# A change to a kernel

A Trainium2 kernel in raw Bass. Each change is traced through the code before it is run; then its result is given, and at the end why.

## The reference

~~~python
import numpy as np
import jax
import jax.numpy as jnp
def _softmax(x, axis=-1):
    return jax.nn.softmax(x, axis=axis)
def _gelu(x):
    return jax.nn.gelu(x, approximate=True)
def _silu(x):
    return jax.nn.silu(x)
def _sigmoid(x):
    return jax.nn.sigmoid(x)
def _layernorm(x, axis=-1, eps=1e-05):
    m = jnp.mean(x, axis=axis, keepdims=True)
    v = jnp.var(x, axis=axis, keepdims=True)
    return (x - m) / jnp.sqrt(v + eps)
def _scatter_add(tgt, idx, src, axis=0):
    return tgt.at[idx].add(src)
def _segment_sum(src, seg, n):
    return jax.ops.segment_sum(src, seg, n)
kernel_name = 'mk_adaln_d1_jaxref_r8_dbde34'
def setup_inputs(seed: int=0):
    np.random.seed(seed)
    _w = jnp.asarray
    def _L0_attn_setup():
        import jax, jax.numpy as jnp
        import numpy as np
        D_MODEL = 128
        NUM_HEADS = 16
        D_K = D_MODEL // NUM_HEADS
        ROPE_THETA = 10000.0
        def _apply_rope(t):
            S, dk = (t.shape[-2], t.shape[-1])
            inv_freq = 1.0 / ROPE_THETA ** (jnp.arange(0, dk, 2) / dk)
            angles = jnp.outer(jnp.arange(S), inv_freq)
            cos = jnp.repeat(jnp.cos(angles), 2, axis=-1).astype(t.dtype)
            sin = jnp.repeat(jnp.sin(angles), 2, axis=-1).astype(t.dtype)
            t_even = t[..., 0::2]
            t_odd = t[..., 1::2]
            t_rot = jnp.stack([-t_odd, t_even], axis=-1).reshape(t.shape)
            return t * cos + t_rot * sin
        key = jax.random.key(seed)
        kx, kq, kk, kv, ko = jax.random.split(key, 5)
        B, S = (4, 256)
        std = (2.0 / (D_MODEL + D_MODEL)) ** 0.5
        def w(k):
            return jax.random.truncated_normal(k, -3.0, 3.0, (D_MODEL, D_MODEL), jnp.float32) * std
        return {'x': jax.random.normal(kx, (B, S, D_MODEL), jnp.float32), 'Wq': w(kq), 'Wk': w(kk), 'Wv': w(kv), 'Wo': w(ko)}
    _L0_attn_in = _L0_attn_setup()
    def _L0_ffn_setup():
        import jax, jax.numpy as jnp
        import numpy as np
        B, S, D, T = (4, 512, 128, 8)
        key = jax.random.key(seed)
        k1, k2, k3, k4 = jax.random.split(key, 4)
        x = jax.random.normal(k1, (B, S, D), dtype=jnp.float32)
        tile_sigs = jax.random.normal(k2, (T, D), dtype=jnp.float32)
        bound = 1.0 / np.sqrt(D)
        W = jax.random.uniform(k3, (T, D, D), minval=-bound, maxval=bound, dtype=jnp.float32)
        b = jax.random.uniform(k4, (T, D), minval=-bound, maxval=bound, dtype=jnp.float32)
        return {'x': x, 'tile_sigs': tile_sigs, 'W': W, 'b': b}
    _L0_ffn_in = _L0_ffn_setup()
    _L0_c = _w((lambda *s: np.random.randn(*s).astype(np.float32) * 0.05)(2, 128))
    _L0_wmod = _w((lambda *s: np.random.randn(*s).astype(np.float32) * 0.05)(128, 6 * 128) * 128 ** (-0.5))
    _d = {'L0_attn_x': _L0_attn_in['x'], 'L0_attn_Wq': _L0_attn_in['Wq'], 'L0_attn_Wk': _L0_attn_in['Wk'], 'L0_attn_Wv': _L0_attn_in['Wv'], 'L0_attn_Wo': _L0_attn_in['Wo'], 'L0_ffn_tile_sigs': _L0_ffn_in['tile_sigs'], 'L0_ffn_W': _L0_ffn_in['W'], 'L0_ffn_b': _L0_ffn_in['b'], 'L0_c': _L0_c, 'L0_wmod': _L0_wmod}
    _x0 = _d['L0_attn_x']
    _d['L0_attn_x'] = jax.random.normal(jax.random.fold_in(jax.random.key(seed), 1), (2, 1024, 128), dtype=_x0.dtype)
    del _x0
    return _d
def reference(L0_attn_x, L0_attn_Wq, L0_attn_Wk, L0_attn_Wv, L0_attn_Wo, L0_ffn_tile_sigs, L0_ffn_W, L0_ffn_b, L0_c, L0_wmod):
    def _L0_attn_ref(x, Wq, Wk, Wv, Wo):
        import jax, jax.numpy as jnp
        import numpy as np
        D_MODEL = 128
        NUM_HEADS = 16
        D_K = D_MODEL // NUM_HEADS
        ROPE_THETA = 10000.0
        def _apply_rope(t):
            S, dk = (t.shape[-2], t.shape[-1])
            inv_freq = 1.0 / ROPE_THETA ** (jnp.arange(0, dk, 2) / dk)
            angles = jnp.outer(jnp.arange(S), inv_freq)
            cos = jnp.repeat(jnp.cos(angles), 2, axis=-1).astype(t.dtype)
            sin = jnp.repeat(jnp.sin(angles), 2, axis=-1).astype(t.dtype)
            t_even = t[..., 0::2]
            t_odd = t[..., 1::2]
            t_rot = jnp.stack([-t_odd, t_even], axis=-1).reshape(t.shape)
            return t * cos + t_rot * sin
        B, S, D = x.shape
        H, dk = (NUM_HEADS, D_K)
        q = jnp.einsum('bsi,io->bso', x, Wq).reshape(B, S, H, dk).swapaxes(1, 2)
        k = jnp.einsum('bsi,io->bso', x, Wk).reshape(B, S, H, dk).swapaxes(1, 2)
        v = jnp.einsum('bsi,io->bso', x, Wv).reshape(B, S, H, dk).swapaxes(1, 2)
        q = _apply_rope(q)
        k = _apply_rope(k)
        scores = jnp.einsum('bhqd,bhkd->bhqk', q, k) / dk ** 0.5
        causal = jnp.tril(jnp.ones((S, S), dtype=bool))
        scores = jnp.where(causal, scores, -jnp.inf)
        attn = jax.nn.softmax(scores, axis=-1)
        out = jnp.einsum('bhqk,bhkd->bhqd', attn, v)
        out = out.swapaxes(1, 2).reshape(B, S, D)
        return jnp.einsum('bsi,io->bso', out, Wo)
    def _L0_ffn_ref(x, tile_sigs, W, b):
        import jax, jax.numpy as jnp
        import numpy as np
        B, S, D, T = (4, 512, 128, 8)
        scores = jnp.einsum('bsd,td->bst', x, jnp.sign(tile_sigs))
        idx = jnp.argmax(scores, axis=-1)
        all_out = jnp.einsum('bsd,tde->bste', x, W) + b[None, None]
        out = jnp.take_along_axis(all_out, idx[:, :, None, None], axis=2)
        return out[:, :, 0, :]
    x = L0_attn_x
    mod = (_silu(L0_c) @ L0_wmod).reshape(L0_c.shape[0], 6, 1, -1)
    sa, ca, ga, sb, cb, gb = (mod[:, 0], mod[:, 1], mod[:, 2], mod[:, 3], mod[:, 4], mod[:, 5])
    ga = (2 * (ga >= 0) - 1) * jnp.maximum(jnp.abs(ga), 0.25)
    gb = (2 * (gb >= 0) - 1) * jnp.maximum(jnp.abs(gb), 0.25)
    h = _layernorm(x, axis=-1) * (1 + ca) + sa
    x = x + ga * _L0_attn_ref(h, L0_attn_Wq, L0_attn_Wk, L0_attn_Wv, L0_attn_Wo)
    h = _layernorm(x, axis=-1) * (1 + cb) + sb
    x = x + gb * _L0_ffn_ref(h, L0_ffn_tile_sigs, L0_ffn_W, L0_ffn_b)
    return x
_drawn_inputs = setup_inputs
def setup_inputs(seed=0):
    import zlib
    import numpy as np
    out = dict(_drawn_inputs(seed))
    spreads = {}
    factors = {'L0_ffn_b': 4.694}
    for name, (base, spread) in spreads.items():
        noise = np.random.default_rng([zlib.crc32(name.encode()), seed]).standard_normal(out[name].shape)
        drawn = base * np.exp(spread * noise) if base else spread * noise
        out[name] = jnp.asarray(drawn.astype(out[name].dtype))
    for name, factor in factors.items():
        out[name] = (out[name] * factor).astype(out[name].dtype)
    return out
~~~

## The kernel

This version passes the check below. Parts that the changes do not touch are left out, as marked.

~~~python
from contextlib import ExitStack
import numpy as np
import concourse.bass as bass
from concourse import mybir
F32 = mybir.dt.float32
BF16 = mybir.dt.bfloat16
ALU = mybir.AluOpType
ACT = mybir.ActivationFunctionType
AX_X = mybir.AxisListType.X
P = 128
BATCH, SEQ, D = 2, 1024, 128
HEADS = 16
DK = D // HEADS
EXPERTS = 8
TILES = SEQ // P
CHUNK = 512
CT = CHUNK // P
GH = 4
GROUPS = BATCH * HEADS // GH
GPB = HEADS // GH
SCALE = float(DK) ** -0.5
EPS = 1e-5
COMBOS = 6
TAKEN_BY = ((slice(0, 3), slice(3, 6, 2), slice(4, 5)), (slice(2, 5), slice(0, 6, 5), slice(1, 2)))
SROWS = COMBOS * DK
ZROWS = 96
MROW = ZROWS
VW = 32
NEG = -1.0e30
def max_items():
    hi = [("diag", h, (i,)) for i in (4, 6) for h in (0, 1)]
    hi += [("wide", h, (6, 4)) for h in (0, 1)] + [("wide", h, (7, 5)) for h in (0, 1)]
    hi += [("two", h, (5, 4, 7, 4)) for h in (0, 1)]
    hi += [("full", h, (i, pr)) for i in range(4, 8) for pr in (0, 1) for h in (0, 1)]
    lo = [("diag", h, (i,)) for i in (0, 2) for h in (0, 1)]
    lo += [("wide", h, (2, 0)) for h in (0, 1)] + [("wide", h, (3, 1)) for h in (0, 1)]
    lo += [("two", h, (1, 0, 3, 0)) for h in (0, 1)]
    return hi, lo
HI, LO = max_items()
ITEMS = HI + LO
NI, NHI = len(ITEMS), len(HI)
STEPS = [(1, j) for j in range(8)] + [(0, j) for j in range(4)]
NS = len(STEPS)
PRING = 3
RING = 3
SLOTS = []
for _k in range(NS):
    SLOTS += [(_k, 0), (_k, 1)] + {1: ["max_low"], 3: ["sums_low"], 9: ["max_high"], 11: ["sums_high"]}.get(_k, [])
assert len(SLOTS) % 2 == 0 and NI % RING == 0
SHARE = [(1, 1, 1, 1), (0, 1, 1, 1), (0, 1, 2, 1), (0, 1, 2, 1), (0, 1, 2, 1), (0, 1, 1, 1), (0, 1, 1, 0), (0, 1, 1, 0),
         (0, 1, 1, 1), (0, 1, 1, 1), (0, 1, 1, 0), (0, 1, 1, 0)]
assert sum(map(sum, SHARE)) == NI and NS % PRING == 0
NORM_AT = sum(map(sum, SHARE[:4]))
LAG = 2
def held_by(engine, always, count, *waits):
    counts = [(s, n if isinstance(n, int) else engine.to_reg(n)) for s, n in waits]
    engine.wait_ge(always, count)
    for s, n in counts:
        engine.wait_ge(s, n)
def rope_tables():
    inv = (1.0 / np.float32(10000.0) ** (np.arange(0, DK, 2, dtype=np.float32) / np.float32(DK))).astype(np.float32)
    ang = np.outer(np.arange(SEQ, dtype=np.float32), inv).astype(np.float32)
    cos = np.repeat(np.cos(ang), 2, axis=-1)
    sin = np.repeat(np.sin(ang), 2, axis=-1)
    sin[:, 0::2] *= -1.0
    both = np.stack([cos, sin]).astype(np.float32).reshape(2, TILES, P, DK)
    return np.ascontiguousarray(both.transpose(2, 0, 1, 3))
def adaln_block_kernel(nc, x, wq, wk, wv, wo, sigs, w_ffn, b_ffn, cond, wmod, rope, out):
    x_t = x.rearrange("b (t p) d -> p (b t) d", p=P)
    out_t = out.rearrange("b (t p) d -> p (b t) d", p=P)
    parts_dram = nc.dram_tensor("parts_dram", (2, GROUPS * GH, DK, COMBOS, SEQ), BF16).ap()
    with ExitStack() as ctx:
        def sb(name, shape, dt=F32):
            return ctx.enter_context(nc.sbuf_tensor(name, shape, dt))
        def psum(name, shape):
            return ctx.enter_context(nc.psum_tensor(name, shape, F32))
        def sem(name):
            return ctx.enter_context(nc.semaphore(name))
        st = psum("st", [P, 4, CHUNK])
        ring = psum("ring", [P, RING, CHUNK])
        pv = psum("pv", [P, CHUNK])
        ident = sb("ident", [P, P])
        ident_bf = sb("ident_bf", [P, P], BF16)
# ... lines 84 to 161 left out
        xh_ready, xt_full, ht_ready = sem("xh_ready"), sem("xt_full"), sem("ht_ready")
        qk_full, v_full, v_read, rot_ready, roped_ready = sem("qk_full"), sem("v_full"), sem("v_read"), sem("rot_ready"), sem("roped_ready")
        qkt_full, part1, res1, part2, part3 = sem("qkt_full"), sem("part1"), sem("res1"), sem("part2"), sem("part3")
        parts_out = [sem(f"parts_out{c}") for c in range(4)]
        kq_in = [[sem(f"kq_in{p}{h}") for h in range(2)] for p in range(2)]
        m_in = [[sem(f"m_in{p}{h}") for h in range(2)] for p in range(2)]
        s_full, s_free = sem("s_full"), sem("s_free")
        rmax_ready, msplit, mparts_ready = sem("rmax_ready"), sem("msplit"), sem("mparts_ready")
        mtp_full, mt_ready = sem("mtp_full"), sem("mt_ready")
        st_full, p_ready, masked, pv_done, vg_ready = sem("st_full"), sem("p_ready"), sem("masked"), sem("pv_done"), sem("vg_ready")
        u_ready, ut_full, rden_done, att_ready = sem("u_ready"), sem("ut_full"), sem("rden_done"), sem("att_ready")
        at_full, at_ready, wo_full, x2_ready = sem("at_full"), sem("at_ready"), sem("wo_full"), sem("x2_ready")
        stats2, aggr2, var2, rstd2, xh2_ready = sem("stats2"), sem("aggr2"), sem("var2"), sem("rstd2"), sem("xh2_ready")
        xt2_full, h2t_ready, sc_full, route, oh_ready = sem("xt2_full"), sem("h2t_ready"), sem("sc_full"), sem("route"), sem("oh_ready")
        oht_full, oht_ready, bias_full = sem("oht_full"), sem("oht_ready"), sem("bias_full")
        x2b_ready, y_full, acc_step, scaled_done = sem("x2b_ready"), sem("y_full"), sem("acc_step"), sem("scaled_done")
        pool_sum, fin_pool, out_done = sem("pool_sum"), sem("fin_pool"), sem("out_done")
        gates_ready = sem("gates_ready")
        y_banks = [st[:, 0, :], st[:, 1, :], st[:, 3, :], ring[:, 2, :], pv[:], st[:, 2, :]]
        def first_bank(what):
            return 2 * (SLOTS.index(what) % 2)
        def max_bank(hl):
            b = first_bank("max_high" if hl else "max_low")
            return st[0:GH * 3 * CT, b, 0:64].bitcast(BF16)
        def sums_bank(c):
            return st[:, first_bank("sums_high" if c else "sums_low"), :]
        def y_tile(n):
            return 2 * (n % 2) + (n // 2) % 2, n // 4
        def qk_bank(c, ten):
            return ring[:, ten, :] if c < 3 else st[:, ten, :]
        block = ctx.enter_context(nc.Block())
        @block.sync
        def _(sp):
            def load_x(c):
                sp.dma_start(x_sb[:, CT * c:CT * c + CT, :], x_t[:, CT * c:CT * c + CT, :]).then_inc(x_in[c], 16)
            load_x(0)
            sp.dma_start(small[32:32 + EXPERTS, :], sigs).then_inc(small_in, 16)
            for n, w in enumerate((wq, wk, wv)):
                sp.dma_start(wqkv[:, D * n:D * n + D], w).then_inc(wqkv_in, 16)
            load_x(1)
            sp.dma_start(rope_sb[:], rope).then_inc(rope_in, 16)
            load_x(2)
            load_x(3)
            sp.dma_start(wo_sb[:], wo).then_inc(late_in, 16)
            sp.dma_start(wffn[:], w_ffn.rearrange("t d e -> d t e")).then_inc(late_in, 16)
# ... lines 207 to 209 left out
            def store_parts(c):
                b = c // 2
                for part in range(3):
                    for ten in range(2):
                        sp.wait_ge((part1, part2, part3)[part], 2 * c + ten + 1)
                        dst = parts_dram[ten, HEADS * b:HEADS * b + HEADS, :, TAKEN_BY[ten][part], CHUNK * (c % 2):CHUNK * (c % 2) + CHUNK]
                        src = parts[:, c % 2, ten, part, :].rearrange("p (o t) -> p o t", o=1)
                        sp.dma_start(dst.rearrange("h d c t -> (h d) c t"),
                                     src.broadcast_to([P, (3, 2, 1)[part], CHUNK])).then_inc(parts_out[c], 16)
            def load_stacks(a, par, hl):
                lo = CHUNK * hl
                for ten, stack in ((0, qs[par]), (1, ks[par])):
                    src = parts_dram[ten, bass.ds(GH * (2 * a + par), GH), :, :, lo:lo + CHUNK]
                    sp.dma_start(stack[0:SROWS, hl, :, :], src.rearrange("h d c t -> (d c) h t")).then_inc(kq_in[par][hl], 16)
            def load_maxima(a, par, hl):
                sp.wait_ge(mt_ready, 2 * (2 * a + par) + (1 if hl else 2))
                sp.dma_start(qs[par][MROW:MROW + 3, hl, :, :], mt[par][hl][:]).then_inc(m_in[par][hl], 16)
            for c in range(2):
# ... lines 228 to 237 left out
            for c in range(2, 4):
                sp.wait_ge(parts_out[c], 16 * 6)
            def group(a, par, loads, more):
                u = 2 * a + par
                load_maxima(a, par, 0)
                if loads:
                    held_by(sp, x_in[0], 16, (st_full, 2 * NS * u + 16))
                    load_stacks(a + 1, par, 1)
                if more:
                    load_maxima(a + par, 1 - par, 1)
                if loads:
                    held_by(sp, x_in[0], 16, (st_full, 2 * NS * (u + 1)))
                    load_stacks(a + 1, par, 0)
# ... lines 251 to 257 left out
            for e in range(4):
                sp.wait_ge(acc_step, 16 * (e + 1) if e < 3 else 80)
                if e < 3:
                    sp.wait_ge(fin_pool, e + 1)
# ... lines 262 to 264 left out
        def _(pe):
            pe.wait_ge(const_done, 1)
            pe.wait_ge(small_in, 32)
            pe.transpose(ring[:, 0, 0:BATCH], small[0:BATCH, :], ident[0:BATCH, 0:BATCH])
            pe.transpose(st[:, 0, 0:EXPERTS], small[32:32 + EXPERTS, :], ident[32:32 + EXPERTS, 32:32 + EXPERTS]).then_inc(small_full, 1)
            def modulation():
                pe.wait_ge(dve_c, 8)
# ... lines 272 to 280 left out
            def x_transposes(c):
                pe.wait_ge(xh_ready, c + 1)
                pe.wait_ge(ht_ready, c)
                for t in range(CT):
                    last = pe.transpose(ring[:, 2, P * t:P * t + P], xh[:, t, :], ident[:])
                last.then_inc(xt_full, 1)
            def projections(c):
# ... lines 288 to 298 left out
                for t in range(CT):
                    last = pe.matmul(pv[:, P * t:P * t + P], ht[:, P * t:P * t + P], wqkv[:, 2 * D:3 * D], start=True, stop=True)
                last.then_inc(v_full, 1)
            def qk_transposes(c):
# ... lines 303 to 321 left out
            def max_item(a, par, n):
                kind, half, what = ITEMS[n]
                q, k = qs[par], ks[par]
                if n == 0:
                    pe.wait_ge(kq_in[par][1], 32 * (a + 1))
                if n == NHI - 16:
                    pe.wait_ge(kq_in[par][0], 32 * (a + 1))
                pe.wait_ge(s_free, NI * (2 * a + par) + n + 1)
                bank = ring[:, n % RING, :]
                def mm(col, pair, i, j, w, start=True, stop=True):
                    return pe.matmul(bank[:, col:col + P * w], q[0:ZROWS, i // CT, 2 * pair + half, P * (i % CT):P * (i % CT) + P],
                                     k[0:ZROWS, j // CT, 2 * pair + half, P * (j % CT):P * (j % CT + w)], start=start, stop=stop)
                if kind == "diag":
                    pe.matmul(bank, ident_bf[:], causal_bf[:].rearrange("p m k -> p (m k)"), start=True, stop=False)
                for pair in range(2):
                    if kind == "diag":
                        for m in range(2):
                            last = mm(P * (2 * m + pair), pair, what[0] + m, what[0] + m, 1, start=False, stop=(pair == 1 and m == 1))
                    elif kind == "wide":
                        last = mm(2 * P * pair, pair, what[0], what[1], 2)
                    elif kind == "two":
                        for m in range(2):
                            last = mm(P * (2 * m + pair), pair, what[2 * m], what[2 * m + 1], 1)
                    elif what[1] == pair:
                        last = mm(0, pair, what[0], 0, 4)
                last.then_inc(s_full, 1)
            def slot_free(u, what, first, more):
                p = SLOTS.index(what) - 2
                while p >= 0 and SLOTS[p] == ("sums_low" if first else None if more else "max_high"):
                    p -= 2
                if p < 0:
                    if first:
                        return mt_ready, 1
                    return (att_ready, 2 * u - 1) if p == -1 else (p_ready, 2 * NS * u + 2)
                if SLOTS[p] == "max_low":
                    return mt_ready, 2 * u + 2
                if SLOTS[p] == "sums_low":
                    return att_ready, 2 * u
                if SLOTS[p] == "max_high":
                    return mt_ready, 2 * u + 3
                k, pair = SLOTS[p]
                return p_ready, 2 * NS * u + 2 * k + pair + 3
            def max_transpose(a, par, hl, *slot_wait):
                held_by(pe, const_done, 1, (mparts_ready, 2 * (2 * a + par) + (1 if hl else 2)), *slot_wait)
                pe.transpose(max_bank(hl), msp[hl][:].rearrange("p k s i -> p (k s i)"), ident_bf[:]).then_inc(mtp_full, 1)
            def score_unit(a, par, k, pair, first, more):
                c, j = STEPS[k]
                u = 2 * a + par
                if k == 0 and pair == 0:
                    pe.wait_ge(m_in[par][1], 16 * (a + 1))
                if k == 8 and pair == 0:
                    pe.wait_ge(m_in[par][0], 16 * (a + 1))
                pe.wait_ge(*slot_free(u, (k, pair), first, more))
                off = max(0, P * j - CHUNK * c)
                for half in range(2):
                    slot = 2 * pair + half
                    last = pe.matmul(st[:, first_bank((k, pair)) + half, off:CHUNK], ks[par][:, j // CT, slot, P * (j % CT):P * (j % CT) + P],
                                     qs[par][:, c, slot, off:CHUNK], start=True, stop=True)
                last.then_inc(st_full, 1)
            def weighted_sum(a, par, k):
                c, j = STEPS[k]
                u = 2 * a + par
                off = max(0, P * j - CHUNK * c)
                if k == 0:
                    pe.wait_ge(vg_ready, u + 1)
                if j == 0:
                    pe.wait_ge(u_ready, 2 * u + (1 - c))
                if P * j >= CHUNK * c:
                    pe.wait_ge(masked, 8 * u + (k - 4) + 1)
                pe.wait_ge(p_ready, 2 * NS * u + 2 * k + 2 + 2)
                for s in range(GH):
                    last = pe.matmul(pv[VW * s:VW * s + VW, off:CHUNK], vg[par][:, j, s, :], prob[k % PRING][:, s, off:CHUNK],
                                     start=(j == 0), stop=(j == (7 if c else 3)))
                last.then_inc(pv_done, 1)
            def sum_transposes(u, c):
                pe.wait_ge(u_ready, 2 * u + (2 - c))
                for t in range(CT):
                    last = pe.transpose(sums_bank(c)[:, P * t:P * t + P], uo[c][:, P * t:P * t + P], ident[:])
                last.then_inc(ut_full, 1)
            def out_transposes(e):
                if e == 0:
                    pe.wait_ge(s_free, RING + NI * GROUPS)
                pe.wait_ge(att_ready, 8 if e < 2 else 16)
                pe.wait_ge(h2t_ready, e)
                for t in range(CT):
                    last = pe.transpose(ring[:, 0, P * t:P * t + P], att[:, CT * (e % 2) + t, GPB * (e // 2):GPB * (e // 2) + GPB, :].rearrange("p g e -> p (g e)"), ident[:])
                last.then_inc(at_full, 1)
            def out_projection(e):
                pe.wait_ge(at_ready, e + 1)
                pe.wait_ge(gates_ready, 1)
                pe.wait_ge(oh_ready, e)
                for t in range(CT):
                    last = pe.matmul(ring[:, 1, P * t:P * t + P], att_t[:, P * t:P * t + P], wo_g[:, e // 2, :], start=True, stop=True)
                last.then_inc(wo_full, 1)
            def norm_transposes(e):
                pe.wait_ge(xh2_ready, e + 1)
                if e:
                    pe.wait_ge(oht_ready, e)
                for t in range(CT):
                    last = pe.transpose(ring[:, 0, P * t:P * t + P], xh[:, t, :], ident[:])
                last.then_inc(xt2_full, 1)
            def routing_scores(e):
                pe.wait_ge(h2t_ready, e + 1)
                pe.wait_ge(x2b_ready, e)
                for t in range(CT):
                    last = pe.matmul(ring[:, 1, EXPERTS * t:EXPERTS * (t + 1)], h2t[e][:, P * t:P * t + P], sign_t[:], start=True, stop=True)
                last.then_inc(sc_full, 1)
            def choice_transpose(e):
                pe.wait_ge(oh_ready, e + 1)
                if e < 3:
                    pe.wait_ge(at_ready, e + 2)
                pe.transpose(ring[:, 0, 0:P], onehot[e][:].rearrange("p t e -> p (t e)"), ident[:]).then_inc(oht_full, 1)
            def chosen_bias(e):
                pe.wait_ge(oht_ready, e + 1)
                if e < 3:
                    pe.wait_ge(x2_ready, e + 2)
                pe.matmul(ring[:, 1, :], onehot_t[:], bias_g[:, e // 2, :, :].rearrange("p t e -> p (t e)"), start=True, stop=True).then_inc(bias_full, 1)
            def experts(e, *which):
                for n in which:
                    t, half = y_tile(n)
                    m = 8 * e + n
                    if m >= len(y_banks):
                        before = m - len(y_banks)
                        if before >= 24:
                            pe.wait_ge(acc_step, 48 + 8 * ((before - 24) // 2 + 1))
                        elif n % 2:
                            pe.wait_ge(scaled_done, 4 * (before // 2 + 1))
                        else:
                            pe.wait_ge(acc_step, 16 * (before // 8) + 8 * ((before % 8) // 4 + 1))
                    pe.matmul(y_banks[m % len(y_banks)], h2t[e][:, P * t:P * t + P],
                              wffn_g[:, e // 2, 4 * half:4 * half + 4, :].rearrange("p t e -> p (t e)"), start=True, stop=True).then_inc(y_full, 1)
            def group(a, par, first, more):
                u = 2 * a + par
                na, npar = a + par, 1 - par
                n = 0
                def items(count):
                    nonlocal n
                    for _ in range(count if more else 0):
                        max_item(na, npar, n)
                        n += 1
                for k in range(NS):
                    items(SHARE[k][0])
                    score_unit(a, par, k, 0, first, more)
                    items(SHARE[k][1])
                    if k >= LAG:
                        weighted_sum(a, par, k - LAG)
                    elif not first:
                        weighted_sum(a + par - 1, 1 - par, NS + k - LAG)
                    items(SHARE[k][2])
                    score_unit(a, par, k, 1, first, more)
                    items(SHARE[k][3])
                    if k == 1:
                        max_transpose(a, par, 0, slot_free(u, "max_low", first, more))
                    if k == 3 and not first:
                        pe.wait_ge(*slot_free(u, "sums_low", first, more))
                        sum_transposes(u - 1, 0)
                    if k == 9 and more:
                        max_transpose(na, npar, 1, slot_free(u, "max_high", first, more))
                    if k == 11:
                        pe.wait_ge(*slot_free(u, "sums_high", first, more))
                        sum_transposes(u, 1)
                    if not more:
                        if k == 1:
                            out_transposes(0)
                        if k == 3:
                            out_projection(0)
                        if k == 6:
                            norm_transposes(0)
                        if k == 7:
                            out_transposes(1)
                        if k == 8:
                            routing_scores(0)
                        if k == 9:
                            out_projection(1)
                        if k == 10:
                            choice_transpose(0)
                        if k == 11:
                            chosen_bias(0)
            pe.sem_inc(pv_done, PRING)
# ... lines 501 to 503 left out
            for n in range(NI):
                if n == 2:
                    qk_transposes(3)
                if n == NHI + 6:
                    pe.wait_ge(res1, 8)
                    pe.wait_ge(rot_ready, 8)
                    pe.wait_ge(v_read, 4)
                    max_transpose(0, 0, 1)
                max_item(0, 0, n)
            group(0, 0, True, True)
# ... lines 514 to 516 left out
            group(3, 1, False, False)
            for k in range(NS - LAG, NS):
                weighted_sum(3, 1, k)
            experts(0, 0, 1)
            pe.wait_ge(att_ready, 15)
            sum_transposes(7, 0)
            for e in range(1, 5):
                experts(e - 1, *((0, 1, 2) if e > 1 else (2,)))
                if e < 4:
                    norm_transposes(e)
                experts(e - 1, 3)
                if e == 1:
                    pe.wait_ge(u_ready, 16)
                    pe.wait_ge(att_ready, 16)
                if e < 3:
                    out_transposes(e + 1)
# ... lines 533 to 544 left out
        def _(act):
# ... lines 546 to 552 left out
            def normed(c):
                b = c // 2
                act.wait_ge(xt_full, c + 1)
                if c:
                    act.wait_ge(v_full, c)
                nc.scalar.activation(ht[:], ring[:, 2, :], ACT.Identity, bias=mod_t[:, 0, b:b + 1], scale=mod_t[:, 1, b:b + 1]).then_inc(ht_ready, 1)
            def copy_v(c):
                b = c // 2
                act.wait_ge(v_full, c + 1)
                nc.scalar.copy(v_tok[:, GPB * b:GPB * b + GPB, CT * (c % 2):CT * (c % 2) + CT, :].rearrange("p g t e -> p t g e"),
                               pv[:].rearrange("p (t g e) -> p t g e", t=CT, g=GPB)).then_inc(v_read, 1)
            def first_parts(c):
                for ten in range(2):
                    act.wait_ge(qkt_full, 2 * c + ten + 1)
                    if c >= 2:
                        act.wait_ge(parts_out[c - 2], 16 * 6)
                    nc.scalar.copy(parts[:, c % 2, ten, 0, :], qk_bank(c, ten)).then_inc(part1, 1)
            def second_parts(c):
                for ten in range(2):
                    act.wait_ge(res1, 2 * c + ten + 1)
                    nc.scalar.copy(parts[:, c % 2, ten, 1, :], resid[:, ten, :]).then_inc(part2, 1)
# ... lines 574 to 576 left out
            for c in range(4):
# ... lines 578 to 581 left out
                if c < 2:
                    copy_v(c + 2)
            def copy_max(a, par, hl):
                u = 2 * a + par
                act.wait_ge(mtp_full, 2 * u + (1 if hl else 2))
                act.wait_ge(m_in[par][hl], 16 * a)
                nc.scalar.copy(mt[par][hl][:], max_bank(hl)).then_inc(mt_ready, 1)
            def probabilities(a, par, k, pair):
                c, j = STEPS[k]
                u = 2 * a + par
                off = max(0, P * j - CHUNK * c)
                unit = 2 * k + pair
                if pair == 0:
                    act.wait_ge(pv_done, NS * u + k + 1)
                act.wait_ge(st_full, 2 * NS * u + unit + 1)
                b0 = first_bank((k, pair))
                nc.scalar.activation(prob[k % PRING][:, 2 * pair:2 * pair + 2, off:CHUNK], st[:, b0:b0 + 2, off:CHUNK],
                                     ACT.Exp, scale=SCALE).then_inc(p_ready, 1)
            def copy_sums(u, c, first):
                act.wait_ge(pv_done, PRING + NS * u + (8 if c else 12))
                if not first:
                    act.wait_ge(ut_full, 2 * u - (1 if c else 0))
                nc.scalar.copy(uo[c][:], pv[:]).then_inc(u_ready, 1)
            def copy_heads(e):
                act.wait_ge(at_full, e + 1)
                act.wait_ge(wo_full, e)
                nc.scalar.copy(att_t[:], ring[:, 0, :]).then_inc(at_ready, 1)
            def modulated(e):
                act.wait_ge(xt2_full, e + 1)
                nc.scalar.activation(h2t[e][:], ring[:, 0, :], ACT.Identity, bias=mod_t[:, 2, e // 2:e // 2 + 1], scale=mod_t[:, 3, e // 2:e // 2 + 1]).then_inc(h2t_ready, 1)
            def copy_choice(e):
                act.wait_ge(oht_full, e + 1)
                act.wait_ge(bias_full, e)
                nc.scalar.copy(onehot_t[:], ring[:, 0, 0:P]).then_inc(oht_ready, 1)
            def scaled_outputs(e, n):
                t, half = y_tile(n)
                act.wait_ge(y_full, 8 * e + n + 1)
                act.wait_ge(oh_ready, e + 1)
                if e >= 2:
                    act.wait_ge(fin_pool, e - 1)
                for q in range(4):
                    k = 4 * half + q
                    slot = (8 * (t - 2) + k) * P
                    nc.scalar.activation(prob[e % 2][:, slot // CHUNK, slot % CHUNK:slot % CHUNK + P],
                                         y_banks[(8 * e + n) % len(y_banks)][:, P * q:P * q + P], ACT.Identity,
                                         scale=onehot[e][:, t, k:k + 1]).then_inc(scaled_done, 1)
            def group(a, par, first, more):
                u = 2 * a + par
                for k in range(NS):
                    probabilities(a, par, k, 0)
                    if not more:
                        if k == 3:
                            copy_heads(0)
                        if k == 7:
                            modulated(0)
                        if k == 8:
                            copy_heads(1)
                        if k == 11:
                            copy_choice(0)
                    if k == 1 and not first:
                        copy_sums(u - 1, 0, False)
                    if k == 2:
                        copy_max(a, par, 0)
                    if k == 9:
                        copy_sums(u, 1, first)
                    if k == 10 and more:
                        copy_max(a + par, 1 - par, 1)
                    probabilities(a, par, k, 1)
            act.sem_inc(p_ready, 2)
            copy_max(0, 0, 1)
            group(0, 0, True, True)
            with act.Fori(0, 3) as it:
                group(it, 1, False, True)
                group(it + 1, 0, False, True)
            group(3, 1, False, False)
            copy_sums(7, 0, False)
            act.wait_ge(pv_done, PRING + NS * GROUPS)
            for e in range(1, 4):
                scaled_outputs(e - 1, 1)
                modulated(e)
                scaled_outputs(e - 1, 3)
                if e < 3:
                    copy_heads(e + 1)
                scaled_outputs(e - 1, 5)
                copy_choice(e)
                scaled_outputs(e - 1, 7)
        @block.vector
        def _(dve):
            def moments(n, src, stat_s, aggr_s, var_s):
                for t in range(CT):
                    nc.vector.bn_stats(stats[:, t, :], src[:, t, :]).then_inc(stat_s, 1)
                dve.wait_ge(stat_s, CT * (n + 1))
                for t in range(CT):
                    nc.vector.bn_aggr(mv[:, t, :], stats[:, t, :]).then_inc(aggr_s, 1)
                dve.wait_ge(aggr_s, CT * (n + 1))
                nc.vector.tensor_scalar(var_eps[:], mv[:, :, 1], EPS, None, ALU.add).then_inc(var_s, 1)
            dve.wait_ge(x_in[0], 16)
            moments(0, x_sb[:, 0:CT, :], stats_done, aggr_done, var_ready)
            dve.wait_ge(small_full, 1)
            nc.vector.tensor_copy(cond_t[:], ring[:, 0, 0:BATCH]).then_inc(dve_c, 1)
            nc.vector.tensor_scalar(sig_neg[:], st[:, 0, 0:EXPERTS], 0.0, None, ALU.is_lt).then_inc(dve_c, 1)
            dve.wait_ge(dve_c, 2)
            nc.vector.scalar_tensor_tensor(out=sign_t[:], in0=st[:, 0, 0:EXPERTS], scalar=0.0, in1=sig_neg[:],
                                           op0=ALU.is_gt, op1=ALU.subtract).then_inc(dve_c, 1)
            dve.wait_ge(exp_c, 2)
# ... lines 687 to 694 left out
            def norm(n, src, rstd_s, out_s):
                dve.wait_ge(rstd_s, n + 1)
                for t in range(CT):
                    last = nc.vector.tensor_scalar(xh[:, t, :], src[:, t, :], mv[:, t, 0:1], rstd[:, t:t + 1], ALU.subtract, ALU.mult)
                last.then_inc(out_s, 1)
            def front_norm(c):
                if c:
                    dve.wait_ge(x_in[c], 16)
                if c:
                    dve.wait_ge(xt_full, c)
                if c:
                    moments(c, x_sb[:, CT * c:CT * c + CT, :], stats_done, aggr_done, var_ready)
                norm(c, x_sb[:, CT * c:CT * c + CT, :], rstd_ready, xh_ready)
# ... lines 708 to 738 left out
            dve.wait_ge(gate_full, 1)
            nc.vector.tensor_copy(gate_raw[:].rearrange("p g d -> p (g d)"), ring[:, 1, :]).then_inc(gate_raw_ready, 1)
            front_norm(1)
            dve.wait_ge(rope_in, 16)
# ... lines 743 to 749 left out
            def max_item(a, par, n):
                kind, half, what = ITEMS[n]
                v = 2 * a + par
                dve.wait_ge(s_full, NI * v + n + 1)
                bank = ring[:, n % RING, :]
                hl = 1 if n < NHI else 0
                t0 = CT * hl
                def to(i, pair, part):
                    return pmax[:, hl, 2 * pair + half, i - t0, part:part + 1]
                if kind == "diag":
                    i = what[0] - t0
                    last = nc.vector.tensor_reduce(pmax[:, hl, half:GH:2, i:i + 2, 0].rearrange("p s i -> p i s"),
                                                   bank.rearrange("p (i a k) -> p i a k", i=2, a=2), AX_X, ALU.max)
                elif kind == "wide":
                    i = what[0] - t0
                    last = nc.vector.tensor_reduce(pmax[:, hl, half:GH:2, i, 1], bank.rearrange("p (a k) -> p a k", a=2), AX_X, ALU.max)
                elif kind == "two":
                    i0, i1 = what[0] - t0, what[2] - t0
                    last = nc.vector.tensor_reduce(pmax[:, hl, half:GH:2, i0:i1 + 1:i1 - i0, 2].rearrange("p s i -> p i s"),
                                                   bank.rearrange("p (i a k) -> p i a k", i=2, a=2), AX_X, ALU.max)
                else:
                    last = nc.vector.tensor_reduce(to(what[0], what[1], 3), bank, AX_X, ALU.max)
                last.then_inc(s_free, 1)
            def row_max(a, par, hl):
                v = 2 * a + par
                dve.wait_ge(s_free, RING + NI * v + (NHI if hl else NI))
                dve.wait_ge(mparts_ready, 2 * v + (1 if hl else 2) - (1 if hl else 2) ) if isinstance(a, int) and v == 0 else \
                    dve.wait_ge(mparts_ready, 2 * (v - 1) + (1 if hl else 2))
                nc.vector.tensor_reduce(rmax[hl][:], pmax[:, hl, :, :, :], AX_X, ALU.max).then_inc(rmax_ready, 1)
            def normalise(u, c):
                dve.wait_ge(ut_full, 2 * u + (2 - c))
                sums = sums_bank(c).rearrange("p (t s e) -> p t s e", t=CT, s=GH)
                nc.vector.reciprocal(rden[c][:], sums[:, :, :, DK]).then_inc(rden_done, 1)
                dve.wait_ge(rden_done, 2 * u + (2 - c))
                out_ap = att[:, CT * c:CT * c + CT, bass.ds(u, 1), :].rearrange("p t o e -> p t (o e)")
                nc.vector.tensor_tensor(out_ap.rearrange("p t (s d) -> p t s d", s=GH), sums[:, :, :, 0:DK],
                                        rden[c][:].rearrange("p t (s o) -> p t s o", o=1).broadcast_to([P, CT, GH, DK]), ALU.mult).then_inc(att_ready, 1)
            def add_attention(e):
                dve.wait_ge(wo_full, e + 1)
                nc.vector.tensor_tensor(x2[e][:].rearrange("p t d -> p (t d)"), x_sb[:, CT * e:CT * e + CT, :].rearrange("p t d -> p (t d)"),
                                        ring[:, 1, :], ALU.add).then_inc(x2_ready, 1)
                dve.wait_ge(x2_ready, e + 1)
                moments(e, x2[e], stats2, aggr2, var2)
            def second_norm(e):
                dve.wait_ge(xt2_full, e)
                norm(e, x2[e], rstd2, xh2_ready)
            def routing(e):
                dve.wait_ge(sc_full, e + 1)
                sv = ring[:, 1, 0:CT * EXPERTS].rearrange("p (t e) -> p t e", t=CT)
                nc.vector.tensor_reduce(smax[:], sv, AX_X, ALU.max).then_inc(route, 1)
                dve.wait_ge(route, 4 * e + 1)
                nc.vector.tensor_tensor(sc[:], sv, smax[:].rearrange("p (t o) -> p t o", o=1).broadcast_to([P, CT, EXPERTS]), ALU.is_ge).then_inc(route, 1)
                dve.wait_ge(route, 4 * e + 2)
                nc.vector.tensor_tensor(sw[:], sc[:], prio[:].rearrange("p (o e) -> p o e", o=1).broadcast_to([P, CT, EXPERTS]), ALU.mult).then_inc(route, 1)
                dve.wait_ge(route, 4 * e + 3)
                nc.vector.tensor_reduce(swm[:], sw[:], AX_X, ALU.max).then_inc(route, 1)
                dve.wait_ge(route, 4 * e + 4)
                nc.vector.tensor_tensor(onehot[e][:, :, 0:EXPERTS], sw[:], swm[:].rearrange("p (t o) -> p t o", o=1).broadcast_to([P, CT, EXPERTS]),
                                        ALU.is_equal).then_inc(oh_ready, 1)
            def add_bias(e):
                dve.wait_ge(bias_full, e + 1)
                x2_flat = x2[e][:].rearrange("p t d -> p (t d)")
                nc.vector.tensor_tensor(x2_flat, x2_flat, ring[:, 1, :], ALU.add).then_inc(x2b_ready, 1)
            def add_experts(e, half):
                if half == 0:
                    dve.wait_ge(x2b_ready, e + 1)
                    dve.wait_ge(oh_ready, e + 1)
                for q in range(4):
                    for t in range(2):
                        n, k = 4 * half + 2 * t, 4 * half + q
                        if q == 0:
                            dve.wait_ge(y_full, 8 * e + n + 1)
                        if k:
                            dve.wait_ge(acc_step, 16 * e + 2 * k + t - 1)
                        nc.vector.scalar_tensor_tensor(out=x2[e][:, t, :], in0=y_banks[(8 * e + n) % len(y_banks)][:, P * q:P * q + P],
                                                       scalar=onehot[e][:, t, k:k + 1], in1=x2[e][:, t, :], op0=ALU.mult, op1=ALU.add).then_inc(acc_step, 1)
            def group(a, par, first, more):
                u = 2 * a + par
                na, npar = a + par, 1 - par
                for n in range(NI):
                    if more:
                        max_item(na, npar, n)
                    elif n == 0:
                        add_attention(0)
                    if n == NORM_AT and not first:
                        normalise(u - 1, 0)
                        if not more:
                            second_norm(0)
                    if n == NHI - 1 and more:
                        row_max(na, npar, 1)
                if more:
                    row_max(na, npar, 0)
                else:
                    routing(0)
                    add_attention(1)
                    second_norm(1)
                normalise(u, 1)
            dve.sem_inc(s_free, RING)
            dve.wait_ge(const_done, 2)
            for n in range(NI):
                if n == 6:
                    split(3)
                max_item(0, 0, n)
                if n == NHI - 1:
                    row_max(0, 0, 1)
            row_max(0, 0, 0)
            group(0, 0, True, True)
            with dve.Fori(0, 3) as it:
                group(it, 1, False, True)
                group(it + 1, 0, False, True)
            group(3, 1, False, False)
            normalise(7, 0)
            add_bias(0)
            for e in range(1, 4):
                add_experts(e - 1, 0)
                routing(e)
                if e < 3:
                    add_attention(e + 1)
                add_experts(e - 1, 1)
                if e < 3:
# ... lines 870 to 872 left out
            for n in range(0, 8, 2):
                for q in range(4):
                    for i in range(2):
# ... lines 876 to 878 left out
                        step = 48 + 4 * n + 2 * q + i
                        dve.wait_ge(acc_step, step - 1 if q else 48 + 4 * n)
                        x2_tile = x2[3][:, t, :]
                        nc.vector.scalar_tensor_tensor(out=x2_tile, in0=y_banks[(24 + n + i) % len(y_banks)][:, P * q:P * q + P],
                                                       scalar=onehot[3][:, t, 4 * half + q:4 * half + q + 1], in1=x2_tile,
                                                       op0=ALU.mult, op1=ALU.add).then_inc(acc_step, 1)
        @block.gpsimd
        def _(pool):
            c_step = [0]
            own = sem("pool_own")
            def link(ins):
                c_step[0] += 1
                ins.then_inc(own, 1)
                pool.wait_ge(own, c_step[0])
# ... lines 893 to 898 left out
            def as_pairs(stack):
                return stack[:].rearrange("p c s t -> p (c s t)").bitcast(F32)
            minus_ones = float(np.frombuffer(np.array([0xBF80BF80], np.uint32).tobytes(), np.float32)[0])
            def clear(i):
                nc.gpsimd.memset(as_pairs(qs[i]), 0.0).then_inc(own, 1)
                link(nc.gpsimd.memset(as_pairs(ks[i]), 0.0))
                c_step[0] += 1
                pool.wait_ge(own, c_step[0])
                link(nc.gpsimd.memset(as_pairs(ks[i])[MROW:P, :], minus_ones))
            def power(var_s, rstd_s, n):
                pool.wait_ge(var_s, n + 1)
                nc.gpsimd.tensor_tensor(rstd[:], var_eps[:], mhalf[:], ALU.pow).then_inc(rstd_s, 1)
            def add_rotated(c):
                if c:
                    pool.wait_ge(qkt_full, 2 * c)
                for h in range(2):
                    pool.wait_ge(rot_ready, 2 * c + h + 1)
                    nc.gpsimd.tensor_tensor(roped[:, 2 * h:2 * h + 2, :], rot_a[:, h, :, :], rot_b[:, h, :, :], ALU.add).then_inc(roped_ready, 1)
            def third_parts(c):
                for ten in range(2):
                    pool.wait_ge(part2, 2 * c + ten + 1)
                    nc.gpsimd.tensor_tensor(parts[:, c % 2, ten, 2, :], resid[:, ten, :], parts[:, c % 2, ten, 1, :], ALU.subtract).then_inc(part3, 1)
# ... lines 921 to 961 left out
            def copy_v(u, par):
                held_by(pool, v_read, 4, *([] if isinstance(u, int) and u < 2 else [(pv_done, PRING + NS * (u - 1))]))
                src = v_tok[:, u, :, :] if isinstance(u, int) else v_tok[:, bass.ds(u, 1), :, :].rearrange("p o t e -> p (o t) e")
                nc.gpsimd.tensor_copy(vg[par][:, :, :, 0:DK], src.rearrange("p t (s d) -> p t s d", s=GH)).then_inc(vg_ready, 1)
# ... lines 966 to 977 left out
            def mask(a, par, k):
                c, j = STEPS[k]
                off = P * j - CHUNK * c
                held_by(pool, const_done, 2, (p_ready, 2 * NS * (2 * a + par) + 2 * k + 2 + 2))
                d = prob[k % PRING][:, :, off:off + P]
                nc.gpsimd.affine_select(out=d, in_=d, compare_op=ALU.is_ge, fill=0.0, base=0,
                                        pattern=[[0, GH], [1, P]], channel_multiplier=-1).then_inc(masked, 1)
            def group(a, par, first, more):
                u = 2 * a + par
                if not first:
# ... lines 988 to 1024 left out
_INS = ["L0_attn_x", "L0_attn_Wq", "L0_attn_Wk", "L0_attn_Wv", "L0_attn_Wo", "L0_ffn_tile_sigs", "L0_ffn_W", "L0_ffn_b",
        "L0_c", "L0_wmod"]
def kernel(**inputs):
# ... lines 1028 to 1031 left out
    for name in _INS:
        a = np.ascontiguousarray(inputs[name])
        arrays[f"in_{name}"] = a
        args.append(nc.dram_tensor(f"in_{name}", a.shape, mybir.dt.from_np(a.dtype), kind="ExternalInput").ap())
    tables = rope_tables()
    arrays["in_rope"] = tables
    args.append(nc.dram_tensor("in_rope", tables.shape, F32, kind="ExternalInput").ap())
    out = nc.dram_tensor("out_x", (BATCH, SEQ, D), F32, kind="ExternalOutput").ap()
# ... lines 1040 to 1043 left out
~~~

## The check

Each version is built for the chip and then run in the instruction-level simulator with its race detector on. The run must end, and the outputs must be finite and agree with the reference within bounds. A version can fail by a data race, a semaphore race, a deadlock, NaN or inf, wrong values, a read of memory that it has not written, or a refusal by the build. The simulator fills memory that was never written with NaN and refuses most reads of bytes that still belong to an earlier tile. The race detector takes semaphore waits and drains, with what follows from them, as order. Queue order serves between TensorE's matmuls and transposes, except in the row-tile case below; on another engine it does not order a compute instruction's write after an earlier compute instruction's read, whatever the distance. It also counts as data races, when nothing orders them, two engines on one PSUM bank and 32-partition quadrant, reads included; two matmuls from different row tiles of one tiling mode into one bank and quadrant; and two Pool instructions in which different Q7 cores both read or both write the same 16 partitions, the cores being counted from each operand's start partition. A wait on an engine's compute instruction covers its earlier compute instructions. Most reads of SBUF or PSUM bytes last written under another tensor's name are refused, padding included.

## Change 1, to the kernel above

~~~diff
--- before.py
+++ after.py
@@ -45,12 +45,12 @@
 RING = 3
 SLOTS = []
 for _k in range(NS):
-    SLOTS += [(_k, 0), (_k, 1)] + {1: ["max_low"], 3: ["sums_low"], 9: ["max_high"], 11: ["sums_high"]}.get(_k, [])
+    SLOTS += [(_k, 0)] + {2: ["max_low"], 3: ["sums_low"], 9: ["max_high"], 10: ["sums_high"]}.get(_k, []) + [(_k, 1)]
 assert len(SLOTS) % 2 == 0 and NI % RING == 0
 SHARE = [(1, 1, 1, 1), (0, 1, 1, 1), (0, 1, 2, 1), (0, 1, 2, 1), (0, 1, 2, 1), (0, 1, 1, 1), (0, 1, 1, 0), (0, 1, 1, 0),
          (0, 1, 1, 1), (0, 1, 1, 1), (0, 1, 1, 0), (0, 1, 1, 0)]
 assert sum(map(sum, SHARE)) == NI and NS % PRING == 0
-NORM_AT = sum(map(sum, SHARE[:4]))
+NORM_LOW, NORM_HIGH = sum(map(sum, SHARE[:3])) + sum(SHARE[3][:2]), sum(map(sum, SHARE[:10])) + sum(SHARE[10][:2])
 LAG = 2
 def held_by(engine, always, count, *waits):
     counts = [(s, n if isinstance(n, int) else engine.to_reg(n)) for s, n in waits]
@@ -352,13 +352,15 @@
                 if p < 0:
                     if first:
                         return mt_ready, 1
-                    return (att_ready, 2 * u - 1) if p == -1 else (p_ready, 2 * NS * u + 2)
+                    return p_ready, 2 * NS * u + (2 if p == -1 else 1)
                 if SLOTS[p] == "max_low":
                     return mt_ready, 2 * u + 2
                 if SLOTS[p] == "sums_low":
                     return att_ready, 2 * u
                 if SLOTS[p] == "max_high":
                     return mt_ready, 2 * u + 3
+                if SLOTS[p] == "sums_high":
+                    return att_ready, 2 * u + 1
                 k, pair = SLOTS[p]
                 return p_ready, 2 * NS * u + 2 * k + pair + 3
             def max_transpose(a, par, hl, *slot_wait):
@@ -462,6 +464,16 @@
                 for k in range(NS):
                     items(SHARE[k][0])
                     score_unit(a, par, k, 0, first, more)
+                    if k == 2:
+                        max_transpose(a, par, 0, slot_free(u, "max_low", first, more))
+                    if k == 3 and not first:
+                        pe.wait_ge(*slot_free(u, "sums_low", first, more))
+                        sum_transposes(u - 1, 0)
+                    if k == 9 and more:
+                        max_transpose(na, npar, 1, slot_free(u, "max_high", first, more))
+                    if k == 10:
+                        pe.wait_ge(*slot_free(u, "sums_high", first, more))
+                        sum_transposes(u, 1)
                     items(SHARE[k][1])
                     if k >= LAG:
                         weighted_sum(a, par, k - LAG)
@@ -470,16 +482,6 @@
                     items(SHARE[k][2])
                     score_unit(a, par, k, 1, first, more)
                     items(SHARE[k][3])
-                    if k == 1:
-                        max_transpose(a, par, 0, slot_free(u, "max_low", first, more))
-                    if k == 3 and not first:
-                        pe.wait_ge(*slot_free(u, "sums_low", first, more))
-                        sum_transposes(u - 1, 0)
-                    if k == 9 and more:
-                        max_transpose(na, npar, 1, slot_free(u, "max_high", first, more))
-                    if k == 11:
-                        pe.wait_ge(*slot_free(u, "sums_high", first, more))
-                        sum_transposes(u, 1)
                     if not more:
                         if k == 1:
                             out_transposes(0)
@@ -629,6 +631,10 @@
                 u = 2 * a + par
                 for k in range(NS):
                     probabilities(a, par, k, 0)
+                    if k == 2:
+                        copy_max(a, par, 0)
+                    if k == 9 and more:
+                        copy_max(a + par, 1 - par, 1)
                     if not more:
                         if k == 3:
                             copy_heads(0)
@@ -640,12 +646,8 @@
                             copy_choice(0)
                     if k == 1 and not first:
                         copy_sums(u - 1, 0, False)
-                    if k == 2:
-                        copy_max(a, par, 0)
                     if k == 9:
                         copy_sums(u, 1, first)
-                    if k == 10 and more:
-                        copy_max(a + par, 1 - par, 1)
                     probabilities(a, par, k, 1)
             act.sem_inc(p_ready, 2)
             copy_max(0, 0, 1)
@@ -831,7 +833,12 @@
                         max_item(na, npar, n)
                     elif n == 0:
                         add_attention(0)
-                    if n == NORM_AT and not first:
+                    if n == NORM_HIGH:
+                        if not more:
+                            routing(0)
+                            add_attention(1)
+                        normalise(u, 1)
+                    if n == NORM_LOW and not first:
                         normalise(u - 1, 0)
                         if not more:
                             second_norm(0)
@@ -840,10 +847,7 @@
                 if more:
                     row_max(na, npar, 0)
                 else:
-                    routing(0)
-                    add_attention(1)
                     second_norm(1)
-                normalise(u, 1)
             dve.sem_inc(s_free, RING)
             dve.wait_ge(const_done, 2)
             for n in range(NI):
~~~

### Trace

1. The hunks, in order.
 - `SLOTS`: the extra entries move between `(k,0)` and `(k,1)`; `max_low` goes to k=2 and `sums_high` to k=10. This sets `first_bank`, hence `max_bank` and `sums_bank`.
 - `NORM_AT` becomes `NORM_LOW` and `NORM_HIGH`.
 - `slot_free`: new values for p<0, and a `sums_high` case returning `att_ready, 2*u+1`.
 - PE `group`: the max and sum transposes move to just after `score_unit(k,0)`.
 - ACT `group`: both `copy_max` calls move to just after `probabilities(k,0)`, the high one at k=9.
 - DVE `group`: `normalise(u,1)` moves to item `NORM_HIGH`, taking `routing(0)` and `add_attention(1)` with it in the last group.

2. The new slot indices: (0,0)=0, (0,1)=1, (1,0)=2, (1,1)=3, (2,0)=4, max_low=5, (2,1)=6, (3,0)=7, sums_low=8, (3,1)=9, (4,0)=10, (4,1)=11, and so on to (8,0)=18, (8,1)=19, (9,0)=20, max_high=21, (9,1)=22, (10,0)=23, sums_high=24, (10,1)=25, (11,0)=26, (11,1)=27. The length is 28, so the even assert holds. Even indices use banks 0 and 1, odd ones 2 and 3. The extras land so: max_low bank 2, sums_low bank 0, max_high bank 2, sums_high bank 0. Before, they were bank 0 (index 4), bank 2 (9), bank 0 (22) and bank 2 (27). All four changed sides.

3. Do the `slot_free` waits name the true previous user? p=-2 is (11,0) of u-1. Its `p_ready` count is 2 + 24(u-1) + 23 = 24u+1. p=-1 is (11,1), 24u+2. Both match the new line. max_low looks at 3=(1,1); (3,0) looks at max_low, `mt_ready` 2u+2; sums_low looks at (2,1); (4,0) looks at sums_low, `att_ready` 2u. max_high looks at (8,1); (10,0) looks at max_high, `mt_ready` 2u+3; sums_high looks at (9,1); (11,0) looks at sums_high, `att_ready` 2u+1. In the first group (4,0) skips sums_low back to (2,1); in the last, (10,0) skips max_high back to (8,1). DVE runs `normalise(u-1,0)` and then `normalise(u,1)`, giving counts 2u and 2u+1. ACT's `mt_ready` runs 1, then 2u+2 and 2u+3. Every count agrees.

4. The first use: `max_transpose(0,0,1)` now writes bank 2 with no slot wait. PE has by then waited `res1` 8, `rot_ready` 8 and `v_read` 4. `qk_bank(3, ten)` is st bank `ten`, whose readers feed `res1`; the projections' banks are in left-out lines, but `rot_ready` 8 is waited on the same queue. Then (0,0) and (0,1) wait `mt_ready` 1, which covers ACT's read of bank 2 before (0,1) writes there.

5. Can DVE's new item positions block PE? The SHARE sums are 4,3,4,4,4,3,2,2,3,3,2,2 = 36. `NORM_LOW` = 11+1 = 12 and `NORM_HIGH` = 32+1 = 33. DVE needs items 0 to 12 before `normalise(u-1,0)`. PE issues 11 items before the k=3 transpose, then item 11, then 12 and 13, then (3,1), item 14, and only then (4,0), which waits `att_ready` 2u. For the high one, 32 items precede the k=10 transpose, and items 32 and 33 precede (10,1) and (11,0). Item 33 needs only item 30's release from the ring of three. No cycle.

6. ACT at k=9: prob(9,0), `copy_max` high, `copy_sums(u,1)`, prob(9,1). PE at k=9: score (9,0), `max_transpose` high, item, `weighted_sum(7)`, item, (9,1). `copy_sums` needs `pv_done` through step 7, which follows the transpose on PE, and the transpose needs (8,1)'s `p_ready` and `mparts_ready`. The maxima come from item 25, issued by the end of k=7. Could Pool split them only after mask(9)? That mask needs (9,1), now behind the transpose, and a cycle would follow. The order in Pool's `group` is in left-out lines; nothing printed shows such an order.

7. ACT at k=2 keeps prob(2,0), `copy_max` low, prob(2,1), against PE's (2,0), transpose low, (2,1). `row_max` low of the next group now follows `normalise(u,1)` on DVE, which needs only k=10 of the same group on PE. This closes.

8. The last group on DVE: `add_attention(0)` at n=0; `normalise(6,0)` and `second_norm(0)` at 12; `routing(0)`, `add_attention(1)` and `normalise(7,1)` at 33; then `second_norm(1)`. PE issues `out_projection(0)` at the end of k=3, before (4,0) waits for `att_ready` 14, and `norm_transposes(0)`, `routing_scores(0)` and `out_projection(1)` at k=6, 8 and 9, before (11,0) waits for 15. The orders are compatible.

9. The tail also uses `sums_bank`. PE after the last group runs `weighted_sum` for k=10 and 11, then `experts(0, 0, 1)`, then `pe.wait_ge(att_ready, 15)` and `sum_transposes(7, 0)`. `experts` has m=0 and 1; m is below 6, so no wait applies, and the targets are `y_banks[0]` = `st[:, 0, :]` and `y_banks[1]` = `st[:, 1, :]`. Are those banks free? (11,0) used banks 0 and 1, and `weighted_sum(3,1,11)` waited `p_ready` 24·7+26, every probability. `normalise(7,1)` read bank 0 and (11,0) waited for `att_ready` 15. So the expert writes are clean.

10. Then `sum_transposes(7, 0)` writes `sums_bank(0)[:, P*t:P*t+P]` for t=0 to 3: all 512 columns. `sums_bank(0)` is `first_bank("sums_low")`, index 8, bank 0. It was index 9, bank 2, which `y_banks` puts last as entry 5, out of the way. The diff leaves `y_banks` alone. Hence the transposes replace the expert result m=0 in st bank 0.

11. Is m=0 read before that? Its reader is `add_experts(0, 0)`: `in0=y_banks[(8*e+n) % len(y_banks)]` with e=0, t=0, n=0. DVE reaches it only after `normalise(7,0)`, which waits `ut_full` 16, the increment of these very transposes. So on every schedule the read comes after the overwrite. No later matmul restores m=0: bank 0's next write is m=6, waiting `acc_step` 8, after those reads. Tile t=0 of chunk 0 therefore adds transposed, undivided attention sums in place of the outputs of experts 0 to 3, for tokens routed to them.

12. Would that surface as something other than wrong values? Both writes are TensorE's own, in queue order, and the PSUM page of the Trainium skill states that matmuls complete in program order, so PSUM writes land in issue order. DVE's reads are ordered by `ut_full` and `y_full`. Both writers use the name `st`, so no foreign-tensor read arises. The transposed values are the finite weighted sums that `normalise` also divides.

13. Remaining places: m=1 in bank 1 is untouched, since the sums occupy one bank. m=2 (st3) and m=5 (st2) come after all units have been read. The first fault that is certain on every printed schedule is step 11's lost expert block. The possible Pool cycle of step 6 rests on unseen lines and ranks below it. The forecast is finite but wrong output for tokens among the first 128 of batch 0.

Verdict before the run: it gives wrong values (chance of passing: 4 in 100).

### Result

The version gave wrong values.

~~~text
output 0 (2, 1024, 128): relative error 1.168e+00 (under 2e-2 is asked for); farthest at (0, 121, 8): 116.79476165771484 for -1.0459660291671753
~~~

## Trying a fix

Steps 10 and 11 found it: `sum_transposes(7, 0)` overwrites m=0 in st bank 0. The farthest value, (0, 121, 8), lies in that first tile, 116.79 for -1.046. The repair must exchange entries 0 and 5 of `y_banks`, so bank 0 is last again.

~~~diff
--- before.py
+++ after.py
@@ -178,5 +178,5 @@
         pool_sum, fin_pool, out_done = sem("pool_sum"), sem("fin_pool"), sem("out_done")
         gates_ready = sem("gates_ready")
-        y_banks = [st[:, 0, :], st[:, 1, :], st[:, 3, :], ring[:, 2, :], pv[:], st[:, 2, :]]
+        y_banks = [st[:, 2, :], st[:, 1, :], st[:, 3, :], ring[:, 2, :], pv[:], st[:, 0, :]]
         def first_bank(what):
             return 2 * (SLOTS.index(what) % 2)
~~~

Now m=0 goes to bank 2, last read by the exponential of (11,1), which `weighted_sum(3, 1, 11)` waits for. Bank 0 receives m=5, likely issued after the printed wait for `att_ready` 16, so `normalise(7, 0)` has read it. Entry parity, and so the reader engine, is unchanged. The failing run ended, which speaks against the Pool cycle of step 6. The remaining risk is an unseen early user of bank 2 before `max_transpose(0, 0, 1)`. Chance of passing: 92 in 100.

The patched version passed the check.

The run confirms the cure by passing; the patched version was not run on a chip. "must exchange entries 0 and 5" is too strong: another order that keeps the low sums' bank for m=5 would serve. In "so bank 0 is last again" the "again" is false, since bank 2 was last before. The forecast guessed at left-out lines for where m=5 is issued. No wait was added and the change stays whole.

## Why change 1 failed

The deciding rule comes from the code: between `sum_transposes(7, 0)` and `normalise(7, 0)`, the bank that `sums_bank(0)` names may hold no expert result that is still to be read. Before the change that bank was st bank 2, which `y_banks` kept for m=5, and the sums had been read by the time of `pe.wait_ge(att_ready, 16)`. The PSUM page has TensorE's writes land in issue order, so a chip would lose the same block; not run there.

The trace in hindsight. The forecast was right, and by the true cause. Step 10 decided it, by setting `sums_bank(0)` in bank 0 beside the unchanged `y_banks`; step 11 showed that the read always follows the overwrite. The recounted slot indices, `NORM_LOW` 12, `NORM_HIGH` 33, the total of 194 for `p_ready` and m=6 waiting `acc_step` 8 all hold.

Steps 4 and 6 leaned on left-out lines: the projections' banks and Pool's `group`. The run finished and reported values, so the Pool cycle that step 6 left open did not occur in it. The patched version keeps that same order on PE and ACT and passes too.

To carry over. When a reorder changes which PSUM bank a computed name such as `first_bank` yields, check every list that names those banks literally, above all where tail code writes one before the computed user has finished.
